# A change to a kernel

A Trainium2 kernel in Tile for eight cores. Each change is traced through the code before it is run; then its result is given, and at the end why.

## The inputs

From the reference program:

~~~python
kernel_name = 'mk_xattn_seq_d2_seqx_r4_cb2633'
~~~

The reference program's inputs, by name, type and shape, before any split over the cores:

~~~text
x: bfloat16 [32, 112, 512]
ctx_2048: bfloat16 [32, 375, 512]
mask_Bx1xSxS2_ff0: bfloat16 [32, 1, 112, 375]
L0_xattn_Wq: bfloat16 [512, 512]
L0_xattn_bq: bfloat16 [512]
L0_xattn_Wk: bfloat16 [512, 128]
L0_xattn_bk: bfloat16 [128]
L0_xattn_Wv: bfloat16 [512, 128]
L0_xattn_bv: bfloat16 [128]
L0_xattn_Wo: bfloat16 [512, 512]
L0_xattn_bo: bfloat16 [512]
L0_xattn_gamma: bfloat16 [512]
L0_xattn_beta: bfloat16 [512]
L1_xattn_Wq: bfloat16 [512, 512]
L1_xattn_bq: bfloat16 [512]
L1_xattn_Wk: bfloat16 [512, 128]
L1_xattn_bk: bfloat16 [128]
L1_xattn_Wv: bfloat16 [512, 128]
L1_xattn_bv: bfloat16 [128]
L1_xattn_Wo: bfloat16 [512, 512]
L1_xattn_bo: bfloat16 [512]
L1_xattn_gamma: bfloat16 [512]
L1_xattn_beta: bfloat16 [512]
~~~

## The kernel

This version passes the check below.

~~~python
from concourse import masks, mybir
B16 = mybir.dt.bfloat16
F32 = mybir.dt.float32
ALU = mybir.AluOpType
ACTF = mybir.ActivationFunctionType
ET = mybir.EngineType
NB, L, S, H = 4, 112, 375, 512
NC, SC = 3, 125
CSHIFT = 65.0
EPS = 1e-6
HL = L // 2
def input_shard_spec():
    return {
        "x": (("core_a", "core_b", "hbm"), None, None),
        "ctx_2048": (("core_a", "core_b", "hbm"), None, None),
        "mask_Bx1xSxS2_ff0": (("core_a", "core_b", "hbm"), None, None, None),
    }
def kernel(tc, ins, outs):
    nc = tc.nc
    out = outs[0]
    x_d, ctx_d, mask_d = ins["x"], ins["ctx_2048"], ins["mask_Bx1xSxS2_ff0"]
    W = [{k: ins[f"L{l}_xattn_{k}"] for k in ("Wq", "bq", "Wk", "bk", "Wv", "bv", "Wo", "bo", "gamma", "beta")}
         for l in range(2)]
    V, P, A, PE = nc.vector, nc.gpsimd, nc.scalar, nc.tensor
    with tc.sbuf_pool(name="res", bufs=1) as res, \
         tc.sbuf_pool(name="wk", bufs=2) as wk, \
         tc.sbuf_pool(name="pp", bufs=12) as ppool, \
         tc.psum_pool(name="ps_s", bufs=3) as ps_s, \
         tc.psum_pool(name="ps_m", bufs=2) as ps_m, \
         tc.manual_schedule(engines={ET.PE, ET.DVE, ET.Activation, ET.Pool}):
        ctx = [res.tile([128, NC, H], B16, name=f"ctx{b}") for b in range(NB)]
        xin = [res.tile([L, H], B16, name=f"xin{b}") for b in range(NB)]
        wq = [res.tile([128, 4, H], B16, name=f"wq{l}") for l in range(2)]
        wqp = [res.tile([128, 4, 4, 128], B16, name=f"wqp{l}") for l in range(2)]
        wkk = [res.tile([128, 4, 128], B16, name=f"wk{l}") for l in range(2)]
        wv = res.tile([128, 4, 2, 128], B16, name="wv")
        wo = [res.tile([128, 4, H], B16, name=f"wo{l}") for l in range(2)]
        brow = res.tile([10, 128], B16, name="brow")
        mrow = res.tile([NB, S], B16, name="mrow")
        vecs = {(k, l): res.tile([L, H], B16, name=f"{k}{l}b") for k in ("bo", "gamma", "beta") for l in range(2)}
        junk = res.tile([128, 512], B16, name="junk")
        def wview(a):
            return a[:, :].rearrange("(k p) n -> p k n", p=128)
        dq = nc.sync.dma_start
        cview = [ctx_d[b].rearrange("(c s) d -> s c d", s=SC) for b in range(NB)]
        dq(out=ctx[0][0:SC, 0, :], in_=cview[0][:, 0, :])
        A.dma_start(out=xin[0][:], in_=x_d[0])
        dq(out=wkk[0][:], in_=wview(W[0]["Wk"]))
        A.dma_start(out=wq[0][:], in_=wview(W[0]["Wq"]))
        for l in range(2):
            dq(out=brow[4 * l:4 * l + 4, :].rearrange("j (g d) -> j g d", d=16),
               in_=W[l]["bq"][:].rearrange("(g j d) -> j g d", j=4, d=16))
            dq(out=brow[8 + l:9 + l, :], in_=W[l]["bv"][:].unsqueeze(0))
        dq(out=mrow[:], in_=mask_d[:, 0, 0, :])
        dq(out=ctx[0][0:SC, 1:3, :], in_=cview[0][:, 1:3, :])
        for l in range(2):
            dq(out=wv[:, :, l, :], in_=wview(W[l]["Wv"]))
        dq(out=ctx[1][0:SC], in_=cview[1])
        dq(out=xin[1][:], in_=x_d[1])
        def load_wo(l):
            v = W[l]["Wo"][:, :].rearrange("(g j d) n -> g d j n", j=4, d=16)
            for g in range(8):
                dq(out=wo[l][16 * g:16 * g + 16, :, :], in_=v[g])
        load_wo(0)
        for k in ("bo", "gamma", "beta"):
            dq(out=vecs[k, 0][:], in_=W[0][k][:].partition_broadcast(L))
        for b in (2, 3):
            dq(out=ctx[b][0:SC], in_=cview[b])
            dq(out=xin[b][:], in_=x_d[b])
            if b == 2:
                dq(out=wkk[1][:], in_=wview(W[1]["Wk"]))
        dq(out=wq[1][:], in_=wview(W[1]["Wq"]))
        load_wo(1)
        for k in ("bo", "gamma", "beta"):
            dq(out=vecs[k, 1][:], in_=W[1][k][:].partition_broadcast(L))
        V.memset(junk[:], 0.0)
        A.preload_act_table(ACTF.Exp)
        ident = res.tile([128, 128], B16, name="ident")
        masks.make_identity(nc, ident[:])
        eo = res.tile([128, 2], F32, name="eo")
        ctxT = res.tile([128, 4, NB * NC, 128], B16, name="ctxT")
        K = res.tile([128, 2, NB, 2, NC, 128], B16, name="K")
        P.memset(ctxT[:, :, :, SC:128], 0.0)
        P.memset(K[:, :, :, :, :, SC:128].rearrange("p l b e c s -> p (l b e c) s"), 0.0)
        mhalf = res.tile([L, 1], F32, name="mhalf")
        P.memset(mhalf[:], -0.5)
        Vp = [res.tile([SC, NC, 2, 8, 32], B16, name=f"Vp{b}") for b in range(NB)]
        Q = [[res.tile([128, 4, L], B16, name=f"Q{l}{b}") for b in range(NB)] for l in range(2)]
        resid = [[res.tile([L, H], B16, name=f"r{l}{b}") for b in range(NB)] for l in range(2)]
        x1 = [res.tile([L, H], B16, name=f"x1{b}") for b in range(NB)]
        O = [[res.tile([128, 448], B16, name=f"O{l}{b}") for b in range(NB)] for l in range(2)]
        Rc = res.tile([128, 16, 2, 7], F32, name="Rc")
        bT = res.tile([128, 10], F32, name="bT")
        bvT = [res.tile([128, L], B16, name=f"bvT{l}") for l in range(2)]
        bobc = [res.tile([L, H], F32, name=f"bobc{l}") for l in range(2)]
        emb = res.tile([SC, NC, NB], B16, name="emb")
        emf = res.tile([SC, NC, NB], F32, name="emf")
        pieces = [(0, 0, L), (1, 0, L), (2, 0, L), (3, 0, HL), (3, HL, HL)]
        mine = [res.tile([n, H], B16, name=f"mine{i}") for i, (_, _, n) in enumerate(pieces)]
        every = [res.tile([n, 8, H], B16, name=f"every{i}") for i, (_, _, n) in enumerate(pieces)]
        wt = ps_m.tile([128, 448], F32, name="warm", tag="misc")
        for _ in range(5):
            PE.matmul(out=wt[:], lhsT=junk[:, 0:128], rhs=junk[:, 0:448], start=True, stop=True)
        idv = ident[:, :].rearrange("p (a e d) -> p a e d", e=2, d=16)
        for e in range(2):
            V.tensor_reduce(out=eo[:, e:e + 1], in_=idv[:, :, e, :], op=ALU.add, axis=mybir.AxisListType.XY)
        lowq = []
        def pop():
            if lowq:
                lowq.pop(0)()
        def flush():
            while lowq:
                pop()
        def mt(shape, dt, name):
            return ps_m.tile(shape, dt, name=name, tag="misc")
        def perm(l, j, eng):
            src = wq[l][:].rearrange("p k (g j d) -> p k g j d", j=4, d=16)[:, :, :, j, :]
            dst = wqp[l][:].rearrange("p k j (g d) -> p k j g d", d=16)[:, :, j, :, :]
            if eng is A:
                A.copy(out=dst, in_=src)
            else:
                eng.tensor_copy(out=dst, in_=src)
        def ctx_tr(m, b, c, i):
            for k in range(4):
                PE.transpose(out=m[:, i, k, 0:SC], in_=ctx[b][0:SC, c, 128 * k:128 * k + 128],
                             identity=ident[0:SC, 0:SC])
        def t_T(b, cs):
            m = mt([128, len(cs), 4, 128], B16, "mct")
            for i, c in enumerate(cs):
                ctx_tr(m, b, c, i)
            V.tensor_copy(out=ctxT[:, :, b * NC + cs[0]:b * NC + cs[-1] + 1, 0:SC].rearrange("p k c s -> p c k s"),
                          in_=m[:, :, :, 0:SC])
            pop()
        def kmm(dst, l, b, c0, c1):
            for k in range(4):
                PE.matmul(out=dst, lhsT=wkk[l][:, k, :], rhs=ctxT[:, k, b * NC + c0:b * NC + c1, 0:SC],
                          start=(k == 0), stop=(k == 3))
        def t_K(l, b):
            m = mt([128, NC, SC], F32, "mk")
            kmm(m[:], l, b, 0, NC)
            ks = wk.tile([128, 1], F32, name="ks")
            kj = wk.tile([128, 75], F32, name="kj")
            V.tensor_scalar(out=kj[:], in0=m[:].rearrange("p c (a f) -> p (c a) f", f=5)[:, :, 2],
                            scalar1=1.0 / 75, scalar2=0.0, op0=ALU.mult, op1=ALU.add, accum_out=ks[:])
            pop()
            kc = wk.tile([128, NC, SC], B16, name="kc")
            V.tensor_scalar(out=kc[:], in0=m[:], scalar1=ks[:], scalar2=None, op0=ALU.subtract)
            pop()
            for e, eng in ((0, V), (1, P)):
                eng.tensor_scalar(out=K[:, l, b, e, :, 0:SC], in0=kc[:], scalar1=eo[:, e:e + 1], scalar2=None,
                                  op0=ALU.mult)
        def t_V(b, l):
            m = mt([128, NC, 128], F32, "mv")
            for c in range(NC):
                for k in range(4):
                    PE.matmul(out=m[:, c], lhsT=ctxT[:, k, b * NC + c, :], rhs=wv[:, k, l, :],
                              start=(k == 0), stop=(k == 3))
            for c in range(NC):
                V.tensor_scalar(out=Vp[b][:, c, l, :, 0:16], in0=m[0:SC, c].rearrange("p (g d) -> p g d", d=16),
                                scalar1=emf[:, c, b:b + 1], scalar2=None, op0=ALU.mult)
                pop()
        def em_fill(b):
            for c in range(NC):
                P.tensor_copy(out=Vp[b][:, c, :, :, 16:32].rearrange("p l g d -> p (l g) d"),
                              in_=emb[:, c, b:b + 1].unsqueeze(2).to_broadcast([SC, 16, 16]))
        def x_tr(m, src):
            for k in range(4):
                PE.transpose(out=m[:, k, :], in_=src[:, 128 * k:128 * k + 128], identity=ident[0:L, 0:L])
        xts = {}
        def t_xT(l, b):
            m = mt([128, 4, L], B16, "mxt")
            x_tr(m, xin[b] if l == 0 else x1[b])
            xt = wk.tile([128, 4, L], B16, name="xt")
            V.tensor_copy(out=xt[:], in_=m[:])
            pop()
            xts[l, b] = xt
        def qmm(m, l, xt, j):
            for k in range(4):
                PE.matmul(out=m, lhsT=wqp[l][:, k, j, :], rhs=xt[:, k, :], start=(k == 0), stop=(k == 3))
        def qev(l, b, m, j0, j1):
            V.tensor_tensor(out=Q[l][b][:, j0:j1, :], in0=m,
                            in1=bT[:, 4 * l + j0:4 * l + j1].unsqueeze(2).to_broadcast([128, j1 - j0, L]),
                            op=ALU.add)
        def t_Q(l, b):
            xt = xts.pop((l, b))
            m = mt([128, 4, L], F32, "mq")
            for j in range(4):
                qmm(m[:, j, :], l, xt, j)
            qev(l, b, m[:], 0, 4)
            pop()
        def t_BO(l):
            m = mt([L, H], F32, "mbo")
            for j in range(4):
                PE.matmul(out=m[:], lhsT=bvT[l][:], rhs=wo[l][:, j, :], start=(j == 0), stop=(j == 3))
            V.tensor_tensor(out=bobc[l][:], in0=m[:], in1=vecs["bo", l][:], op=ALU.add)
        def t_resid0(b):
            P.tensor_tensor(out=resid[0][b][:], in0=xin[b][:], in1=bobc[0][:], op=ALU.add)
        def t_OP(l, b, r0, n, dst, last=False):
            flush()
            m = mt([n, H], F32, "mo")
            PE.matmul(out=m[:], lhsT=ident[0:L, r0:r0 + n], rhs=resid[l][b][:], start=True, stop=False)
            for j in range(4):
                if n == L:
                    lhsT = O[l][b][:, L * j:L * j + L]
                else:
                    o = 224 * (r0 // HL) + HL * j
                    lhsT = O[l][b][:, o:o + HL]
                PE.matmul(out=m[:], lhsT=lhsT, rhs=wo[l][:, j, :], start=False, stop=(j == 3))
            st = wk.tile([n, 6], F32, name="st")
            V.bn_stats(out=st[:], in_=m[:])
            mv = wk.tile([n, 2], F32, name="mvv")
            rs = wk.tile([n, 1], F32, name="rs")
            t = wk.tile([n, H], F32, name="t")
            def ln1():
                V.bn_aggr(out=mv[:], in_=st[:])
                P.tensor_scalar(out=rs[:], in0=mv[:, 1:2], scalar1=EPS, scalar2=None, op0=ALU.add)
                P.tensor_tensor(out=rs[:], in0=rs[:], in1=mhalf[0:n], op=ALU.pow)
            def ln2():
                V.scalar_tensor_tensor(out=t[:], in0=m[:], scalar=mv[:, 0:1], in1=vecs["gamma", l][0:n, :],
                                       op0=ALU.subtract, op1=ALU.mult)
                if last:
                    V.scalar_tensor_tensor(out=dst[:], in0=t[:], scalar=rs[:, 0:1], in1=vecs["beta", l][0:n, :],
                                           op0=ALU.mult, op1=ALU.add)
                else:
                    P.tensor_scalar(out=t[:], in0=t[:], scalar1=rs[:, 0:1], scalar2=None, op0=ALU.mult)
                    P.tensor_tensor(out=dst[:], in0=t[:], in1=vecs["beta", l][0:n, :], op=ALU.add)
            lowq.extend([ln1, ln2])
            if last:
                flush()
        def t_resid1(b):
            P.tensor_tensor(out=resid[1][b][:], in0=x1[b][:], in1=bobc[1][:], op=ALU.add)
        units = [(l, b, h, c) for l in range(2) for b in range(NB) for h in range(2) for c in range(NC)]
        NU = len(units)
        pt = {}
        def by_rows(l, b):
            return l == 1 and b == 3
        def scores(u):
            l, b, h, c = units[u]
            sa = [ps_s.tile([128, 2, 512], F32, name="sc", tag="sc") for _ in range(2)]
            for e in range(2):
                for r in range(4):
                    rows = slice(32 * r, 32 * r + 32)
                    if by_rows(l, b):
                        rhs = Q[l][b][rows, :, HL * h:HL * h + HL]
                    else:
                        rhs = Q[l][b][rows, 2 * h:2 * h + 2, :]
                    PE.matmul(out=sa[r // 2][:, r % 2, 224 * e:224 * e + 224], lhsT=K[rows, l, b, e, c, :], rhs=rhs,
                              start=True, stop=True, tile_position=(32 * r, 0), skip_group_check=True)
            return sa
        def exps(u, sa):
            pt[u] = []
            for i in range(2):
                p = ppool.tile([SC, 2, 448], B16, name="pt", tag="pt")
                A.activation(out=p[:], in_=sa[i][0:SC, :, 0:448], func=ACTF.Exp, bias=-CSHIFT, scale=0.25)
                pt[u].append(p)
        d1s = {}
        def av(g):
            l, b, h, _ = units[3 * g]
            t = mt([128, 448], F32, "nd")
            for c in range(NC):
                p = pt.pop(3 * g + c)
                for e in range(2):
                    for q in range(4):
                        PE.matmul(out=t[32 * q:32 * q + 32, 224 * e:224 * e + 224],
                                  lhsT=Vp[b][:, c, l, 2 * q + e, :], rhs=p[q // 2][:, q % 2, 224 * e:224 * e + 224],
                                  start=(c == 0 and e == 0), stop=(c == 2), tile_position=(0, 32 * q),
                                  skip_group_check=True)
            d1 = wk.tile([128, 2, 7, 32], F32, name="d1")
            V.transpose(out=d1[:].rearrange("p e m k -> p (e m k)"), in_=t[:])
            d1s[g] = d1
        def norm(g):
            l, b, h, _ = units[3 * g]
            d1 = d1s.pop(g)
            ot = wk.tile([128, 7, 2, 16], B16, name="ot")
            lowq.extend([
                lambda: V.reciprocal(out=Rc[:, g], in_=d1[:, :, :, 16]),
                lambda: V.tensor_tensor(out=ot[:].rearrange("p m e d -> p e m d"), in0=d1[:, :, :, 0:16],
                                        in1=Rc[:, g].unsqueeze(3).to_broadcast([128, 2, 7, 16]), op=ALU.mult),
                lambda: V.transpose(out=O[l][b][:, 224 * h:224 * h + 224],
                                    in_=ot[:].rearrange("p m e d -> p (m e d)")),
            ])
        bg = {i: [] for i in range(NU + 1)}
        bg[0] += [(t_V, 0, 0)]
        bg[1] += [(t_T, 1, (0, 1))]
        bg[2] += [(em_fill, 1), (t_T, 1, (2,))]
        bg[3] += [(t_K, 0, 1), (t_xT, 0, 1)]
        bg[4] += [(t_Q, 0, 1), (t_V, 1, 0)]
        bg[5] += [(t_BO, 0)] + [(t_resid0, b) for b in range(NB)]
        for b in range(1, 8):
            o, l = 6 * b, b // 4
            nl, nb = (b + 1) // 4, (b + 1) % 4
            pl, pb = (b - 1) // 4, (b - 1) % 4
            bg[o + 1] += [(t_OP, pl, pb, 0, L, x1[pb] if pl == 0 else mine[pb])]
            if b < 7:
                if nl == 0:
                    bg[o] += [(t_T, nb, (0, 1))]
                    bg[o + 1] = [(t_T, nb, (2,))] + bg[o + 1]
                    bg[o + 2] += [(em_fill, nb)]
                bg[o + 2] += [(t_K, nl, nb), (t_xT, nl, nb)]
                bg[o + 3] += [(t_Q, nl, nb)]
                bg[o + 4] += [(t_V, nb, nl)]
            if l == 1:
                bg[o + 5] += [(t_resid1, b - 4)]
        bg[18] = [(t_BO, 1)] + bg[18]
        for j in range(4):
            bg[13 + j] += [(perm, 1, j, P)]
        bg[47] += [(t_OP, 1, 3, 0, HL, mine[3], True)]
        sends = {24 + 6 * (i + 1) + 4: i for i in range(3)}
        def warm(n):
            for _ in range(n):
                PE.matmul(out=wt[:], lhsT=junk[:, 0:128], rhs=junk[:, 0:448], start=True, stop=True)
        pm = ps_s.tile([128, 2, 4, 256], B16, name="p0", tag="sc")
        pk = ps_s.tile([128, 2, 512], F32, name="p1", tag="sc")
        px = ps_s.tile([128, 2, 4, 256], B16, name="p2", tag="sc")
        ctx_tr(pm, 0, 0, 0)
        A.copy(out=ctxT[:, :, 0, 0:SC], in_=pm[:, 0, :, 0:SC])
        for k in range(4):
            PE.transpose(out=px[:, 0, k, 0:L], in_=xin[0][:, 128 * k:128 * k + 128], identity=ident[0:L, 0:L])
        xt0 = wk.tile([128, 4, L], B16, name="xt")
        V.tensor_copy(out=xt0[:], in_=px[:, 0, :, 0:L])
        kmm(pk[:, 0, 0:SC], 0, 0, 0, 1)
        ks0 = wk.tile([128, 1], F32, name="ks")
        kj0 = wk.tile([128, 75], F32, name="kj")
        V.tensor_scalar(out=kj0[:, 0:25], in0=pk[:, 0, 0:SC].rearrange("p (a f) -> p a f", f=5)[:, :, 2],
                        scalar1=1.0 / 25, scalar2=0.0, op0=ALU.mult, op1=ALU.add, accum_out=ks0[:])
        def kev0(c, src):
            for e in range(2):
                V.tensor_scalar(out=K[:, 0, 0, e, c, 0:SC], in0=src, scalar1=ks0[:], scalar2=eo[:, e:e + 1],
                                op0=ALU.subtract, op1=ALU.mult)
        kev0(0, pk[:, 0, 0:SC])
        warm(4)
        mb = mt([128, 10], B16, "mb")
        PE.transpose(out=mb[:], in_=brow[:], identity=ident[0:10, 0:10])
        mm = mt([SC, NC, 4], B16, "mm")
        for c in range(NC):
            PE.transpose(out=mm[:, c, :], in_=mrow[:, SC * c:SC * c + SC], identity=ident[0:4, 0:4])
        perm(0, 0, V)
        perm(0, 1, A)
        V.tensor_copy(out=bT[:], in_=mb[:])
        A.activation(out=emb[:], in_=mm[:], func=ACTF.Exp)
        pq = ps_s.tile([128, 2, 512], F32, name="p3", tag="sc")
        for j in range(2):
            qmm(pq[:, 0, L * j:L * j + L], 0, xt0, j)
        qev(0, 0, pq[:, 0, 0:2 * L].rearrange("p (j l) -> p j l", l=L), 0, 2)
        mc1 = mt([128, 1, 4, 128], B16, "mct")
        ctx_tr(mc1, 0, 1, 0)
        A.copy(out=ctxT[:, :, 1, 0:SC], in_=mc1[:, 0, :, 0:SC])
        mc2 = mt([128, 1, 4, 128], B16, "mct")
        ctx_tr(mc2, 0, 2, 0)
        V.tensor_copy(out=ctxT[:, :, 2, 0:SC], in_=mc2[:, 0, :, 0:SC])
        sa = scores(0)
        exps(0, sa)
        mk1 = mt([128, SC], F32, "mk1")
        kmm(mk1[:], 0, 0, 1, 2)
        mk2 = mt([128, SC], F32, "mk2")
        kmm(mk2[:], 0, 0, 2, 3)
        kev0(1, mk1[:])
        V.tensor_copy(out=emf[:], in_=emb[:])
        em_fill(0)
        perm(0, 2, P)
        perm(0, 3, P)
        kev0(2, mk2[:])
        def t_Q0b():
            m = mt([128, 2, L], F32, "mq0")
            for j in range(2):
                qmm(m[:, j, :], 0, xt0, 2 + j)
            qev(0, 0, m[:], 2, 4)
            for l in range(2):
                P.tensor_copy(out=bvT[l][:], in_=bT[:, 8 + l:9 + l].to_broadcast([128, L]))
        bg[0] = [(t_Q0b,)] + bg[0]
        groups = [list(range(8))]
        with tc.collective(replica_groups=groups, shared_outs=[e[:] for e in every], sems=5) as cc:
            sems = cc.sems
            def send(i):
                cc.remote_dma_broadcast_einops(every[i][:], mine[i][:], remote_sem=sems[i],
                                               repeat="R p f -> S p R f")
            for u in range(NU):
                nxt = scores(u + 1) if u + 1 < NU else None
                if u > 0:
                    exps(u, sa)
                sa = nxt
                if u % 3 == 0 and u > 0:
                    av(u // 3 - 1)
                    norm(u // 3 - 1)
                for t in bg[u]:
                    t[0](*t[1:])
                if u % 3 == 2:
                    flush()
                if u in sends:
                    send(sends[u])
            send(3)
            av(NU // 3 - 1)
            norm(NU // 3 - 1)
            flush()
            t_OP(1, 3, HL, HL, mine[4], True)
            send(4)
            for i in range(5):
                cc.wait_inc(sems[i], 16, acquire=[every[i][:]])
        ov = out.rearrange("(r b) l d -> b l r d", b=NB)
        for i, (b, r0, n) in enumerate(pieces):
            dq(out=ov[b][r0:r0 + n], in_=every[i][:])
~~~

## The check

Each version is built for the chip and then run in the instruction-level simulator with its race detector on. The run must end, and the outputs must be finite and agree with the reference within bounds. A version can fail by a data race, a semaphore race, a deadlock, NaN or inf, wrong values, a read of memory that it has not written, or a refusal by the build. The simulator fills memory that was never written with NaN and refuses most reads of bytes that still belong to an earlier tile. Tile gives a tile its slot at its first write; tiles of one tag take their slots in the order in which the code first writes them, while other ready work may be reordered; a deadlock over slots is found when the kernel is built.

## Change 1, to the kernel above

~~~diff
--- before.py
+++ after.py
@@ -281,31 +281,36 @@
             ])
         bg = {i: [] for i in range(NU + 1)}
         bg[0] += [(t_V, 0, 0)]
-        bg[1] += [(t_T, 1, (0, 1))]
-        bg[2] += [(em_fill, 1), (t_T, 1, (2,))]
-        bg[3] += [(t_K, 0, 1), (t_xT, 0, 1)]
-        bg[4] += [(t_Q, 0, 1), (t_V, 1, 0)]
-        bg[5] += [(t_BO, 0)] + [(t_resid0, b) for b in range(NB)]
+        bg[1] += [(t_T, 1, (0, 1)), (t_xT, 0, 1)]
+        bg[2] += [(em_fill, 1), (t_T, 1, (2,)), (t_Q, 0, 1)]
+        bg[3] += [(t_K, 0, 1)]
+        bg[4] += [(t_V, 1, 0)]
+        bg[5] += [(t_xT, 0, 2), (t_BO, 0)] + [(t_resid0, b) for b in range(NB)]
         for b in range(1, 8):
             o, l = 6 * b, b // 4
             nl, nb = (b + 1) // 4, (b + 1) % 4
+            ml, mb_ = (b + 2) // 4, (b + 2) % 4
             pl, pb = (b - 1) // 4, (b - 1) % 4
-            bg[o + 1] += [(t_OP, pl, pb, 0, L, x1[pb] if pl == 0 else mine[pb])]
             if b < 7:
                 if nl == 0:
                     bg[o] += [(t_T, nb, (0, 1))]
-                    bg[o + 1] = [(t_T, nb, (2,))] + bg[o + 1]
+                    bg[o + 1] += [(t_T, nb, (2,))]
                     bg[o + 2] += [(em_fill, nb)]
-                bg[o + 2] += [(t_K, nl, nb), (t_xT, nl, nb)]
-                bg[o + 3] += [(t_Q, nl, nb)]
-                bg[o + 4] += [(t_V, nb, nl)]
+                bg[o + 1] += [(t_Q, nl, nb)]
+                bg[o + 2] += [(t_K, nl, nb)]
+                bg[o + 5] += [(t_V, nb, nl)]
+                if b < 6:
+                    bg[o + 5] += [(t_xT, ml, mb_)]
+            bg[o + (4 if b < 7 else 1)] += [(t_OP, pl, pb, 0, L, x1[pb] if pl == 0 else mine[pb])]
             if l == 1:
                 bg[o + 5] += [(t_resid1, b - 4)]
         bg[18] = [(t_BO, 1)] + bg[18]
         for j in range(4):
             bg[13 + j] += [(perm, 1, j, P)]
-        bg[47] += [(t_OP, 1, 3, 0, HL, mine[3], True)]
-        sends = {24 + 6 * (i + 1) + 4: i for i in range(3)}
+        bg[46] += [(t_OP, 1, 3, 0, HL, mine[3], True)]
+        sends = {24 + 6 * (i + 1) + 5: i for i in range(2)}
+        sends[45] = 2
+        sends[47] = 3
         def warm(n):
             for _ in range(n):
                 PE.matmul(out=wt[:], lhsT=junk[:, 0:128], rhs=junk[:, 0:448], start=True, stop=True)
@@ -388,7 +393,6 @@
                     flush()
                 if u in sends:
                     send(sends[u])
-            send(3)
             av(NU // 3 - 1)
             norm(NU // 3 - 1)
             flush()
~~~

### Trace

1. The diff, hunk by hunk.
- `bg[1]`–`bg[5]`: `t_xT(0,1)` moves to 1, `t_Q(0,1)` to 2, and `t_xT(0,2)` is added at 5. This touches tag `xt` (wk, 2 buffers), psum tag `misc` (2 buffers) and `Q[0][1]`.
- Loop: `t_Q` moves to o+1, `t_K` stays at o+2, `t_V` moves to o+5, and `t_xT` for block b+2 goes to o+5. `t_OP` for block b-1 moves from o+1 to o+4, except b=7, where it stays at o+1. `t_resid1` is untouched at o+5.
- Tail: `t_OP(1,3,0,HL,mine[3],True)` moves from `bg[47]` to `bg[46]`. `sends` becomes {35:0, 41:1, 45:2, 47:3}.
- The `send(3)` after the unit loop is removed.

2. Is each `xt` written before it is read? `t_xT(0,1)` runs at u=1 and `t_Q(0,1)` pops key (0,1) at u=2. `t_xT(0,2)` at u=5 feeds `t_Q(0,2)` at o+1=7 (b=1). For b=1, ml,mb_ = 0,3: `t_xT(0,3)` at 11, `t_Q(0,3)` at 13. For b=5: `t_xT(1,3)` at 35, `t_Q(1,3)` at b=6, 37. `b < 6` stops at block 7, so no key is missing or doubled. `xt0` is last used by `t_Q0b` at u=0; at most one later tile is live, so two buffers are enough.

3. Does a layer-1 transpose read `x1` before it exists? `x1[0]` comes from `t_OP(0,0)` at b=1, u=10, while `t_xT(1,0)` comes at b=2, u=17. `x1[1]`: 16 against 23. `x1[2]`: 22 against 29. `x1[3]`: 28 against 35. The deferred `ln2` that writes `x1` is drained by `t_V`'s three pops at o+5 or by `if u % 3 == 2: flush()`, which o+5 meets (11, 17, 23, 29). At u=29 the `t_V` for the next block precedes `t_xT` in the list. `t_resid1(0)` at 29 reads `x1[0]`, also long written.

4. Are Q, K and Vp ready for the scores? `scores(6)` is called at u=5 and needs `Q[0][1]` (u=2) and `K[..,1..]` (u=3). `scores(12)` at u=11 needs `Q[0][2]` (7) and K (8). `scores(42)` at 41 needs `Q[1][3]` (37) and K (38). Vp for block 2 is written at u=11 and first read by `av` of units 12–14 at u=15. `perm(1,j)` runs at 13–16, before `t_Q(1,0)` at 19. `perm(0,2)` and `perm(0,3)` precede the loop. All of these close.

5. Can the two `misc` slots lock? `t_OP` at o+4 leaves `m` live with `ln1, ln2` in `lowq`. At o+5, `t_V` takes the other slot, and its pops after each evacuation emit `ln1` and `ln2`. `t_xT` then takes `mo`'s slot, after its readers have been issued. For b=7, `t_OP(1,2)` at 43 is followed by no further `misc` tile until `av(14)` at 45, and u=44 flushes (44 % 3 = 2). No cycle forms.

6. Are the sends after their data? `mine[0]`: `t_OP(1,0)` at b=5, u=34; u=35 flushes before `if u in sends`. `mine[1]`: 40, flushed 41, sent 41. `mine[2]`: 43, flushed 44, sent 45. `mine[3]`: `last=True` flushes inside `t_OP` at 46, sent at 47. Each index is sent once, with its own `sems[i]`; `send(4)` stays. The five `wait_inc` calls still have five senders, so dropping the old `send(3)` loses nothing.

7. Operands of each moved `t_OP`: it reads `resid[l][b]`, `O[l][b]`, `wo[l]` and `vecs`. `t_OP(0,0)` at 10: `O[0][0]` halves come from `norm(0)` at u=3 and `norm(1)` at u=6, and `resid[0]` from u=5. `t_OP(1,0)` at 34: `t_resid1(0)` at 29. `t_OP(1,1)` at 40: `t_resid1(1)` at 35. `t_OP(1,2)` at 43: `t_resid1(2)` at 41, `O[1][2]` from `norm(12)` at 39 and `norm(13)` at 42, the latter drained by `t_OP`'s opening `flush()`.

8. The tail `t_OP(1,3,0,HL,...)` at u=46. The O half: g=14 covers units 42–44, `av(14)`/`norm(14)` run at u=45, and the opening `flush()` emits the transpose into `O[1][3][:, 0:224]`. With r0=0 the slice `o = HL*j` stays within 0..223. So O is ready.

9. Is `resid[1][3]` ready there? The read is `PE.matmul(out=m[:], lhsT=ident[0:L, r0:r0 + n], rhs=resid[l][b][:], start=True, stop=False)`. Its only writer is `t_resid1(b)`: `P.tensor_tensor(out=resid[1][b][:], ...)`. The schedule line is `bg[o + 5] += [(t_resid1, b - 4)]`; for b=7, o=42, so `t_resid1(3)` sits in `bg[47]`. `t_resid0` fills only `resid[0]`, and no memset or DMA touches `resid[1]`.

10. Before the change both calls shared `bg[47]`: the loop appended `t_resid1` first and the `t_OP` line came after it, so the write preceded the read. Now the read is traced at u=46 and the write at u=47. Dependencies follow the traced accesses, so the matmul gets no wait on that write; the later Pool write instead becomes a write after a read. With the first write after the read, `resid[1][3]` holds no slot or data at the read. The whole [112, 512] tile is the moving operand, so every byte of it is unwritten.

11. Can scheduling rescue it? `manual_schedule` lists PE and Pool, and a reordering that put the write first would break the traced read-then-write order. The second half, `t_OP(1,3,HL,...)` after the loop, does read after u=47 and is sound.

12. Ranking: steps 2–7 found the other moves ordered. The one fault is step 9, certain on every schedule: a matmul over a residual tile that nothing has written. The NaN fill would carry into `mine[3]`, but the read of unwritten memory comes first, so a refusal of that read is the forecast.

Verdict before the run: it reads memory that it has not written, or goes out of bounds (chance of passing: 3 in 100).

### Result

The version read memory that it had not written, or went out of bounds.

~~~text
concourse.bass_interp.WorkerFailure: Worker process crashed during simulation: 2 (exit code 1), 3 (exit code 1), 4 (exit code 1), 5 (exit code 1), 7 (exit code 1), 8 (exit code 1)
Worker 2 raised RuntimeError: Attempt to read data for sbuf tensor r13_212 (id: 56) accessed memory that's uninitialized
(The other workers' errors are in this exception's `raised`, and on stderr.)
~~~

## Trying a fix

Step 9 found this fault. The message's `r13_212` (id 56, worker 2) is the tile named `r13`, `resid[1][3]`, read at 46 and first written at 47. A repair must trace `t_resid1(3)` before that read; moving it to `bg[46]` keeps the earlier `t_OP`.

~~~diff
--- before.py
+++ after.py
@@ -304,5 +304,5 @@
             bg[o + (4 if b < 7 else 1)] += [(t_OP, pl, pb, 0, L, x1[pb] if pl == 0 else mine[pb])]
             if l == 1:
-                bg[o + 5] += [(t_resid1, b - 4)]
+                bg[o + (5 if b < 7 else 4)] += [(t_resid1, b - 4)]
         bg[18] = [(t_BO, 1)] + bg[18]
         for j in range(4):
~~~

For b=7 the loop now puts `t_resid1(3)` into `bg[46]`, and the first-half `t_OP` is appended after it, so the matmul waits for the Pool write. Its inputs are older: `x1[3]` is flushed by 29 and `bobc[1]` is written at 18. No tile or semaphore is added. The other three residuals already precede their reads. The remaining risk is a fault in the moved sends or slots that the refused read hid, which looks small. Chance of passing: 94 in 100.

The patched version passed the check.

The pass confirms that tracing `t_resid1(3)` ahead of the first-half `t_OP` in `bg[46]` cures the fault under the check; the patched version was not run on a chip. All moves of change 1 stay; the patch moves one more entry, `t_resid1(3)`, which change 1 had left at u=47. The matmul now waits for a Pool sum traced in its own unit. Any unit from 30 to 45 would also serve, with more distance, since both inputs are written by then. No hunk was tested alone.

## Why change 1 failed

Tile derives dependencies from the order of traced accesses, so in code without a run-time loop, as here, a write traced after a read never supplies it. That rule comes from the language and the code; the run confirmed the unwritten read. Before the change, the loop's append put `t_resid1` ahead of `t_OP` inside `bg[47]`. A chip, not run, would be harmed: the matmul would take whatever bytes stood there into the first 56 rows of that block's output.

The trace in hindsight. Step 9 decided it, with step 10 giving the old order inside `bg[47]`, which the code shows; the result bears out step 12's view that the refusal comes before any NaN in `mine[3]`.

Step 10's "holds no slot" follows from the rule that a tile gets its slot at its first write. The message does not refute it: it reports only that the memory read for that tensor was uninitialized.

The recount of the other unit numbers holds: in the failing version the `t_OP` calls for `x1` are at 10, 16, 22 and 28, `t_resid1` at 29, 35, 41 and 47, and the sends in the loop at 35, 41, 45 and 47. The patched version changes only the last `t_resid1`, to 46. It keeps the moves of `t_xT`, `t_Q`, `t_V`, `t_OP` and the sends, and its pass bears out steps 2 to 8 for the check.

To carry over. When entries of a hand-written schedule move to earlier units, list for each moved call every tile that it reads and the unit of that tile's writer, including writers that the diff leaves in place and the last trip of the loop. When entries move to later units, list the readers of every tile that they write in the same way.
